# A change to a kernel

A Trainium2 kernel in raw Bass. Each change is traced through the code before it is run; then its result is given, and at the end why.

## The inputs

From the reference program:

~~~python
kernel_name = 'mk_conv_preact_d4_conv_nhwc768_r4_5d7ad4'
~~~

The reference program's inputs, by name, type and shape:

~~~text
x: float32 [8, 32, 32, 192]
L0_conv_w_qkv: float32 [192, 576]
L0_conv_b_qkv: float32 [576]
L0_conv_w_proj: float32 [192, 192]
L0_conv_b_proj: float32 [192]
L0_conv_rel_pos_h: float32 [63, 16]
L0_conv_rel_pos_w: float32 [63, 16]
L1_conv_registers: float32 [16, 192]
L1_conv_qkv_w: float32 [576, 192]
L1_conv_qkv_b: float32 [576]
L1_conv_out_w: float32 [192, 192]
L1_conv_out_b: float32 [192]
L2_conv_qkv_w: float32 [576, 192]
L2_conv_qkv_b: float32 [576]
L2_conv_proj_w: float32 [192, 192]
L2_conv_proj_b: float32 [192]
L2_conv_rel_pos_h: float32 [63, 16]
L2_conv_rel_pos_w: float32 [63, 16]
L3_conv_sin: float32 [32, 32, 16]
L3_conv_cos: float32 [32, 32, 16]
L3_conv_mask: float32 [12, 1024, 1024]
L3_conv_wq: float32 [192, 192]
L3_conv_bq: float32 [192]
L3_conv_wk: float32 [192, 192]
L3_conv_bk: float32 [192]
L3_conv_wv: float32 [192, 192]
L3_conv_bv: float32 [192]
L3_conv_lepe_w: float32 [5, 5, 1, 192]
L3_conv_lepe_b: float32 [192]
L3_conv_wo: float32 [192, 192]
L3_conv_bo: float32 [192]
~~~

## The kernel

This version passes the check below. Parts that the changes do not touch are left out, as marked.

~~~python
from contextlib import ExitStack
import numpy as np
import concourse.bass as bass
from concourse import mybir
ALU = mybir.AluOpType
ACT = mybir.ActivationFunctionType
AX = mybir.AxisListType
F32, BF16 = mybir.dt.float32, mybir.dt.bfloat16
P = 128
IMAGES, SIDE, CHANNELS, HEADS = 8, 32, 192, 12
TOKENS = SIDE * SIDE
DIM = CHANNELS // HEADS
GROUPS = 3
G = HEADS // GROUPS
HALF = CHANNELS // 2
CHUNKS = TOKENS // P
TILES = CHUNKS * G
Q = 32
BANK = 512
SCALE = float(DIM) ** -0.5
# ... lines 21 to 28 left out
def alone(eng):
    eng.nop(nofuse=True)
def need(eng, sem, value, solo=False):
    if isinstance(value, int) and value <= 0:
        return
    eng.wait_ge(sem, value)
    if solo:
        alone(eng)
def images(eng, body):
    body(0, 0, False)
    body(1, 1, False)
    with eng.Fori(1, IMAGES // 2 - 1) as p:
        body(2 * p, 0, False)
        body(2 * p + 1, 1, False)
    body(IMAGES - 2, 0, False)
    body(IMAGES - 1, 1, True)
def normalise_block(nc, sems, name, x_in, xn_out, stream_out, bias, gavg, lepe=None):
    with ExitStack() as ctx:
        def sb(n, shape):
            return ctx.enter_context(nc.sbuf_tensor(f"{name}_{n}", shape, F32))
        def sem(n):
            return sems.enter_context(nc.semaphore(f"{name}_{n}"))
        X2 = sb("x", [HALF, 2, 2, TOKENS])
        XN2 = sb("xn", [HALF, 2, 2, TOKENS])
        ST2 = sb("stream", [HALF, 2, 2, TOKENS])
# ... lines 54 to 78 left out
            wv_sb = sb("wv", [HALF, 2, CHANNELS])
            bv_sb = sb("bv", [HALF, 2])
            lw_sb = sb("lw", [HALF, 2, TAPS * TAPS])
            lb_sb = sb("lb", [HALF, 2])
            wo_sb = sb("wo", [HALF, 2, CHANNELS])
# ... lines 84 to 93 left out
        block = ctx.enter_context(nc.Block())
# ... lines 95 to 207 left out
        def _(act):
            act.wait_ge(loaded_c, 16 * consts)
            if lepe:
                act.wait_ge(pad_set, 1)
            def image(b, slot, last):
                X, ST = X2[:, slot], ST2[:, slot]
                act.wait_ge(loaded_x, 16 * b + 16)
                alone(act)
                need(act, stored_st, 16 * (b - 1), solo=True)
                nc.scalar.activation(ST[:, 0, :], X[:, 0, :], ACT.Identity, bias=bias_sb[:, 0:1])
                nc.scalar.activation(ST[:, 1, :], X[:, 1, :], ACT.Identity, bias=bias_sb[:, 1:2]).then_inc(st_ready, 1)
                if lepe:
                    act.wait_ge(v_ready, b + 1)
                    for m in range(2):
                        nc.scalar.activation(VP[:, m, 2:2 + SIDE, 2:2 + SIDE],
                                             ps_v[0:HALF, 2 * m:2 * m + 2, :].rearrange("p a (y x) -> p (a y) x", x=SIDE),
                                             ACT.Identity, bias=bv_sb[:, m:m + 1]).then_inc(v_padded, 1)
            images(act, image)
        @block.gpsimd
        def _(pool):
            nc.gpsimd.memset(power[:], -0.5).then_inc(powered, 1)
            pool.wait_ge(powered, 1)
            with pool.Fori(0, IMAGES) as b:
                pool.wait_ge(power_set, b + 1)
                nc.gpsimd.tensor_tensor(rstd[:], var[:], power[:], ALU.pow).then_inc(powered, 1)
def attend_block(nc, sems, name, kind, xn, stream, w, ident):
    rel, window, rotary = kind == "rel", kind == "window", kind == "rotary"
# ... lines 235 to 237 left out
    SLOTS = 4 if window else 2
    PROBS = 2 if rotary else 4
    PTSLOTS = 5 if rotary else 8
    UNITS = GROUPS * IMAGES
    YS = 1 if rotary else 2
    LAG = 0 if rotary else 1
    WIDTHS = [BANK, BANK] + ([P] if window else [])
    PIECES = len(WIDTHS)
    STARTS = [BANK * i for i in range(PIECES)]
    with ExitStack() as ctx:
        def sb(n, shape, dt=F32):
            return ctx.enter_context(nc.sbuf_tensor(f"{name}_{n}", shape, dt))
        def sem(n):
            return sems.enter_context(nc.semaphore(f"{name}_{n}"))
        S = ctx.enter_context(nc.psum_tensor(f"{name}_S", [P, SLOTS, KEYS], F32))
        PT = ctx.enter_context(nc.psum_tensor(f"{name}_PT", [P, 2, BANK], F32))
        O = ctx.enter_context(nc.psum_tensor(f"{name}_O", [P, BANK], F32))
        M = ctx.enter_context(nc.psum_tensor(f"{name}_M", [P, BANK], F32))
        ident_sb = sb("ident", [P, P])
        wo_sb = sb("wo", [P, CHANNELS])
        wv_sb = sb("wv", [HALF, 2, G * DIM])
        bv_sb = sb("bv", [G * DIM, 1])
        XTOK = BANK if rotary else KTOK
        X = sb("X", [HALF, 2, XTOK])
        PTS = sb("PTS", [P, PTSLOTS, KEYS])
        OSB = sb("OSB", [P, BANK])
        Y = sb("Y", [HALF, YS, BANK])
        VT = OSB[0:G * DIM, :] if rotary else sb("VT", [G * DIM, BANK])[:]
        V = sb("V", [P, 2, VC, G, DIM])
        PROB = sb("PROB", [P, PROBS, KEYS])
        nmax = sb("nmax", [P, 4])
        sums = sb("sums", [P, TILES])
        inverse = sb("inverse", [P, TILES // 2])
        KK = sb("KK", [P if rel else DIM * len(PAIRS), 2, G, KTOK], BF16)
        if rel:
# ... lines 273 to 275 left out
            QC = sb("QC", [DIM, G, TOKENS])
            RHW = sb("RHW", [2 * Q, G, TOKENS])
            RP = sb("RP", [2 * Q, PARTS, G, TOKENS], BF16)
            tab_h = sb("tab_h", [DIM, 2 * SIDE - 1])
            tab_w = sb("tab_w", [DIM, 2 * SIDE - 1])
        else:
            QQ = sb("QQ", [DIM * len(PAIRS), G, TOKENS], BF16)
        whole = sb("whole", [P, BANK])
        inverse_wide = (whole if rotary else sb("inverse_wide", [P, BANK]))[:].rearrange("p (t x) -> p t x", x=Q)
# ... lines 285 to 299 left out
        NW = len(weights)
# ... lines 301 to 308 left out
        consts_loaded = sem("consts_loaded")
        loaded = sem("loaded")
# ... lines 311 to 322 left out
        SPLIT_STEPS, REL_STEPS = 4, 3 * G if rel else 0
        UNIT_STEPS = SPLIT_STEPS * PIECES + REL_STEPS
# ... lines 325 to 328 left out
        s_ready = sem("s_ready")
        max_done = sem("max_done")
        exp_done = sem("exp_done")
        turned = sem("turned")
        evac_dve, evac_act = sem("evac_dve"), sem("evac_act")
        pv_done = sem("pv_done")
        o_out = sem("o_out")
        wo_loaded = sem("wo_loaded")
        y_stored = [sem(f"y_stored{s}") for s in range(YS)]
# ... lines 338 to 340 left out
        LOADS = NW + (3 if rotary else 1)
# ... lines 342 to 355 left out
        jobs = []
        def job(step, pe, dve=(), act=()):
            jobs.append((step, pe, list(dve), list(act)))
        def project(w_sb, rows, half):
            def run(n, par):
                cols = slice(STARTS[half], STARTS[half] + WIDTHS[half])
                if rotary:
                    cols = slice(0, BANK)
                    if half == 1:
                        nc.tensor.wait_ge(loaded_more, 16 * 3 * (n + 1))
                        alone(nc.tensor)
                for k in range(2):
                    last = nc.tensor.matmul(M[0:rows, 0:cols.stop - cols.start], w_sb[:, k, :], X[:, k, cols],
                                            start=k == 0, stop=k == 1)
                return last
            return run
# ... lines 372 to 401 left out
                    lambda par: nc.vector.tensor_scalar(whole[:], M[:], weights["bqk"][:, 0:1], None, ALU.add)])
# ... lines 403 to 462 left out
        TAIL_AT = {22: (0, 0), 24: (0, 1), 26: (0, 2)}
        TAIL_AFTER = {3: (1, 0), 4: (1, 1), 6: (1, 2)}
# ... lines 465 to 472 left out
        block = ctx.enter_context(nc.Block())
# ... lines 474 to 596 left out
            def unit(hg, b):
                n = hg * IMAGES + b + 2
                store_outputs(hg, b, 0)
                if rel:
                    split_pieces(n)
                    store_outputs(hg, b, 1)
                    split_relative(n)
                else:
                    store_outputs(hg, b, 1)
                    split_pieces(n)
# ... lines 607 to 629 left out
        def _(pe):
            def scores(u, par, tiles):
# ... lines 632 to 651 left out
                for one in todo:
                    for out_, q_, k_, *ends in one:
                        start, stop = ends or (True, True)
                        last = nc.tensor.matmul(out_, q_, k_, start=start, stop=stop)
                    last.then_inc(s_ready, 1)
            def turn(u, t):
                T = TILES * u + t
                pe.wait_ge(exp_done, T + 1)
                for h in range(TURNS):
# ... lines 661 to 666 left out
                    for j in range(4):
                        k = BANK * h + P * j
                        last = nc.tensor.transpose(PT[:, bank, P * j:P * j + P], PROB[:, t % PROBS, k:k + P], ident_sb[:])
                    last.then_inc(turned, 1)
            def output(u, par, c):
# ... lines 672 to 679 left out
                for i, (vj, j) in enumerate(blocks):
                    for g in range(G):
                        last = nc.tensor.matmul(O[Q * g:Q * g + DIM, P * (c % 4):P * (c % 4) + P], V[:, par, vj, g, :],
# ... lines 683 to 692 left out
            def tail(n, half, which, before):
                before()
                if which == 0:
                    pe.wait_ge(tail_dve, 4 * n + 2 * half + 1)
                    alone(pe)
                    for cc in range(4):
                        last = nc.tensor.matmul(M[:, P * cc:P * cc + P],
                                                inverse_wide[:, G * cc:G * cc + G, :].rearrange("p g x -> p (g x)"),
                                                ident_sb[:], start=True, stop=True)
                else:
# ... lines 703 to 707 left out
                    last = nc.tensor.matmul(M[0:HALF, :], wo_sb[:, m * HALF:(m + 1) * HALF],
                                            OSB[:], start=True, stop=True)
                last.then_inc(tail_ready, 1)
            def prologue():
                pe.wait_ge(consts_loaded, 16 * len(const))
                pe.wait_ge(w_scaled, PREPARED)
                for j in range(NJ):
                    prep(0, 0, j, (lambda j=j: prep_out(pe, 0, j - 1)) if j else (lambda: None))
            def body(u, par, first, last):
# ... lines 717 to 728 left out
                for t in range(TILES):
# ... lines 730 to 739 left out
                    if t in TAIL_AFTER and not first:
                        half, which = TAIL_AFTER[t]
# ... lines 742 to 747 left out
                    if t in TAIL_AT:
                        half, which = TAIL_AT[t]
                        tail(u, half, which, before)
                        before = lambda half=half, which=which: tail_out(pe, u, half, which)
            def epilogue():
                n = UNITS - 1
                output(n, 1, CHUNKS - 1)
                before = lambda: tail_out(pe, n, 0, 2)
                for half, which in TAIL_AFTER.values():
                    tail(n, half, which, before)
                    before = lambda half=half, which=which: tail_out(pe, n, half, which)
            pairs(pe, prologue, body, epilogue)
        @block.vector
        def _(eng):
            def scale_k(n):
                eng.wait_ge(loaded, 16 * LOADS * (n + 1))
                for ap in scaled:
                    last = nc.vector.tensor_scalar(ap, ap, SCALE, None, ALU.mult)
                last.then_inc(w_scaled, 1)
            def prep(n, par, j):
# ... lines 768 to 770 left out
                done = sum(count_dve[:j])
                for f in jobs[j][2]:
                    if f == "wait":
                        eng.wait_ge(prep_dve, PD * n + done)
# ... lines 775 to 780 left out
            def invert(n, half, split_before=0):
# ... lines 782 to 784 left out
                nc.vector.reciprocal(inverse[:], sums[:, 16 * half:16 * half + 16]).then_inc(inverted, 1)
# ... lines 786 to 788 left out
            def tail(n, half, which):
                if which:
                    return
                eng.wait_ge(o_out, 2 * n + half + 1)
                eng.wait_ge(tail_ready, 6 * n + 3 * half + 1)
                nc.vector.tensor_tensor(OSB[:], M[:], OSB[:], ALU.mult).then_inc(tail_dve, 1)
            def row_max(u, t):
                c, g = divmod(t, G)
                T = TILES * u + t
                eng.wait_ge(s_ready, T + 1)
                if rel:
                    nc.vector.tensor_reduce(nmax[:, t % 4:t % 4 + 1], S[:, t % SLOTS, :], AX.X, ALU.max,
                                            negate=True).then_inc(max_done, 1)
                    return
                need(eng, turned, TURNS * (T - PROBS + 1))
                if window:
                    add = mask_sb[:, 0 if c == 0 else 2 if c == CHUNKS - 1 else 1, :]
                else:
                    add = mask_sb[:, g, c, :]
                    if g == 0 and c % (CHUNKS // 2) == 0:
                        eng.wait_ge(mask_loaded[c // (CHUNKS // 2)], MASKS * (u + 1))
# ... lines 810 to 813 left out
            def evacuate(u, par, t):
# ... lines 815 to 817 left out
                eng.wait_ge(turned, TURNS * (TILES * u + t) + 1)
                if g == 0 or (rotary and g == 1):
                    pts_free(eng, u, par, t)
                nc.vector.tensor_copy(PTS[:, pts_slot(par, t), 0:BANK], PT[:, 0, :]).then_inc(evac_dve, 1)
            def prologue():
                nc.vector.memset(O[:], 0.0).then_inc(w_scaled, 1)
                eng.wait_ge(consts_loaded, 16 * len(const))
                if rel:
                    nc.vector.tensor_copy(KREL[:], PROB[:, 1, :]).then_inc(w_scaled, 1)
                    for p in range(2):
                        for g in range(G):
                            nc.vector.tensor_copy(KK[96:P, p, g, :], PROB[96:P, 0, :]).then_inc(w_scaled, 1)
                scale_k(0)
                for j in range(NJ):
                    prep(0, 0, j)
            def body(u, par, first, last):
# ... lines 834 to 854 left out
            def epilogue():
                n = UNITS - 1
                invert(n, 1)
                tail(n, 1, 0)
            pairs(eng, prologue, body, epilogue)
        @block.scalar
        def _(act):
# ... lines 862 to 867 left out
            def tail(n, half, which):
                if not which:
                    return
                k = 2 * half + which - 1
                act.wait_ge(tail_ready, 6 * n + 3 * half + which + 1)
                need(act, y_stored[k % YS], 16 * (4 // YS * n + k // YS))
                nc.scalar.copy(Y[:, k % YS, :], M[0:HALF, :]).then_inc(tail_act, 1)
            def exponential(u, t):
                T = TILES * u + t
                act.wait_ge(max_done, T + 1)
                if rel:
                    need(act, turned, TURNS * (T - PROBS + 1))
                src = S[:, t % SLOTS, :] if rel else PROB[:, t % PROBS, :]
                nc.scalar.activation(PROB[:, t % PROBS, :], src, ACT.Exp, bias=nmax[:, t % 4:t % 4 + 1],
                                     scale=1.0 if rel else -1.0, accum_out=sums[:, t:t + 1]).then_inc(exp_done, 1)
            def evacuate(u, par, t):
# ... lines 884 to 886 left out
                act.wait_ge(turned, TURNS * (TILES * u + t + 1))
# ... lines 888 to 890 left out
                nc.scalar.copy(PTS[:, pts_slot(par, t), k0:k0 + BANK], PT[:, 1, :]).then_inc(evac_act, 1)
            def outputs(u, half):
                act.wait_ge(pv_done, CHUNKS * u + 4 * half + 4)
                nc.scalar.copy(OSB[:], O[:]).then_inc(o_out, 1)
            def prologue():
                for j in range(NJ):
                    prep(0, 0, j)
            def body(u, par, first, last):
                exponential(u, 0)
                for t in range(TILES):
                    if t + 1 < TILES:
                        exponential(u, t + 1)
                    if t == 2 and not first:
                        outputs(u - 1, 1)
                    if t - 1 in TAIL_AFTER and not first:
                        tail(u - 1, *TAIL_AFTER[t - 1])
                    if t - 1 in job_at and not last:
                        prep(u + 1, 1 - par, job_at[t - 1])
                    if t - 1 in TAIL_AT:
                        tail(u, *TAIL_AT[t - 1])
                    if t == (20 if rotary else 18):
                        outputs(u, 0)
                    evacuate(u, par, t)
            def epilogue():
                n = UNITS - 1
                outputs(n, 1)
# ... lines 917 to 922 stand in the diff
    xn = scratch("xn_scratch")
    streams = [scratch(f"stream{i}") for i in range(3)] + [out]
    x = a["x"]
    sems = ExitStack()
    for i, kind in enumerate(("rel", "window", "rel", "rotary")):
        pre = f"L{i}_"
# ... lines 929 to 935 stand in the diff
    return w.reshape(2, HALF, -1).transpose(1, 0, 2)
def _by_group(w):
    return _halves(w).reshape(HALF, 2, GROUPS, G * DIM).transpose(2, 0, 1, 3)
def _spread_heads(w):
    z = np.zeros(w.shape[:-1] + (G, Q), w.dtype)
    z[..., 0:DIM] = w.reshape(w.shape[:-1] + (G, DIM))
    return z.reshape(w.shape[:-1] + (P,))
def _turn_pairs(w):
    return w.reshape(w.shape[:-1] + (-1, 2))[..., ::-1].reshape(w.shape)
def _layouts(inp):
    f = np.float32
    a = {}
    a["x"] = inp["x"].reshape(IMAGES, TOKENS, 2, HALF).transpose(0, 3, 2, 1)
    a["ident"] = np.eye(P, dtype=f)
# ... lines 950 to 955 left out
    wo = {0: inp["L0_conv_w_proj"], 1: inp["L1_conv_out_w"].T, 2: inp["L2_conv_proj_w"].T, 3: inp["L3_conv_wo"].T}
    bo = {0: inp["L0_conv_b_proj"], 1: inp["L1_conv_out_b"], 2: inp["L2_conv_proj_b"], 3: inp["L3_conv_bo"]}
    for i in range(4):
        if i == 3:
            (wq, wk, wv), (bq, bk, bv) = qkv[3], bias[3]
        else:
            wq, wk, wv = (qkv[i][:, n * CHANNELS:(n + 1) * CHANNELS] for n in range(3))
            bq, bk, bv = (bias[i][n * CHANNELS:(n + 1) * CHANNELS] for n in range(3))
        def by(b):
            return b.reshape(GROUPS, G * DIM)
        p = f"L{i}_"
        a[p + "wv"], a[p + "bv"] = _by_group(wv), by(bv)[:, :, None]
        a[p + "wo"] = _spread_heads(wo[i].T.reshape(CHANNELS, GROUPS, G * DIM).transpose(1, 0, 2)).transpose(0, 2, 1)
        a[p + "bo"] = bo[i].reshape(2, HALF).T
        if i in (0, 2):
            a[p + "wqk"] = np.concatenate([_by_group(wq), _by_group(wk)], axis=-1)
# ... lines 972 to 983 stand in the diff
                    a[p + "w" + n] = np.concatenate([_by_group(turned(wq)), _by_group(turned(wk))], axis=-1)
                    a[p + "b" + n] = np.concatenate([by(turned(bq)), by(turned(bk))], axis=-1)[:, :, None]
        if i == 1:
            regs = np.zeros((CHANNELS, P), f)
            regs[:, 0:REGS] = inp["L1_conv_registers"].T
            a[p + "regs"] = _halves(regs)
            mask = np.full((P, 3, KEYS_W), -1e30, f)
            for n, c, k0 in ((0, 0, 0), (1, 1, 0), (2, CHUNKS - 1, CHUNKS - 3)):
                q, k = P * c + np.arange(P), P * k0 + np.arange(3 * P)
                ok = np.ones((P, 3 * P), bool)
                for qi, ki in ((q // SIDE, k // SIDE), (q % SIDE, k % SIDE)):
                    start = np.clip(qi - WINDOW // 2, 0, SIDE - WINDOW)[:, None]
                    ok &= (ki[None, :] >= start) & (ki[None, :] < start + WINDOW)
                mask[:, n, 0:3 * P][ok] = 0
# ... lines 998 to 1020 left out
~~~

## The check

Each version is built for the chip and then run in the instruction-level simulator with its race detector on. The run must end, and the outputs must be finite and agree with the reference within bounds. A version can fail by a data race, a semaphore race, a deadlock, NaN or inf, wrong values, a read of memory that it has not written, or a refusal by the build. The simulator fills memory that was never written with NaN and refuses most reads of bytes that still belong to an earlier tile.

## Change 1, to the kernel above

~~~diff
--- before.py
+++ after.py
@@ -917,6 +917,558 @@
                 tail(n, 1, 1)
                 tail(n, 1, 2)
             pairs(act, prologue, body, epilogue)
+def attend_rel(nc, sems, name, xn, stream, w, ident):
+    UNITS = GROUPS * IMAGES
+    STEPS = 2 * CHUNKS
+    RING, PRING = 3, 4
+    AHEAD = 12
+    JOBS = {1: ("sel1", "qk0"), 2: ("inv1", "qk1"), 3: ("v",), 4: ("nm1", "wo10"), 5: ("wo11",), 6: ("rel0",),
+            8: ("rel1",), 9: ("sel0", "rel2"), 10: ("rel3",), 11: ("inv0",), 12: ("nm0", "wo00"), 13: ("wo01",)}
+    ORDER = [n for s in range(STEPS) for n in
+             [("st", s, pr, sd) for pr in range(2) for sd in range(2)] + list(JOBS.get(s, ()))]
+    AT = {n: i for i, n in enumerate(ORDER)}
+    BY_DVE = ("sel0", "sel1", "inv0", "inv1", "qk0", "qk1", "v")
+    TAIL1 = {"sel1", "inv1", "wo10", "wo11"}
+    MADE = {"qk0", "qk1", "rel0", "rel1", "rel2", "rel3"}
+    SKIP = {0: TAIL1, UNITS - 2: MADE, UNITS - 1: MADE | {"v", "nm0"}, UNITS: set(ORDER) - TAIL1}
+    START = [("qk0", 0), ("qk1", 0)] + [(f"rel{r}", 0) for r in range(4)] + [("qk0", 1), ("qk1", 1), ("v", 0)] + [
+        (f"rel{r}", 1) for r in range(4)] + [("nm0", 0)]
+    assert len(ORDER) % RING == 0
+    def kind(n):
+        return "dve" if n in BY_DVE else "act"
+    def tally(names, k):
+        return sum(k in ("pe", kind(n)) for n in names)
+    def used(u):
+        skip = SKIP.get(u, ()) if isinstance(u, int) else ()
+        return [n for n in ORDER if n not in skip]
+    def base(u, k):
+        started = tally([n for n, _ in START], k)
+        if isinstance(u, int) and u == 0:
+            return started
+        if isinstance(u, int) and u >= UNITS - 1:
+            return base(u - 1, k) + tally(used(u - 1), k)
+        return tally(ORDER, k) * u + started - tally(TAIL1, k)
+    def upto(u, n, k):
+        mine = used(u)
+        return base(u, k) + tally(mine[:mine.index(n) + 1], k)
+    def begun(n, v, k):
+        return tally([m for m, _ in START[:START.index((n, v)) + 1]], k)
+    def slot(n):
+        return AT[n] % RING
+    with ExitStack() as ctx:
+        def sb(n, shape):
+            return ctx.enter_context(nc.sbuf_tensor(f"{name}_{n}", shape, F32))
+        def sem(n):
+            return sems.enter_context(nc.semaphore(f"{name}_{n}"))
+        S = ctx.enter_context(nc.psum_tensor(f"{name}_S", [P, 2, 2, BANK], F32))
+        T = ctx.enter_context(nc.psum_tensor(f"{name}_T", [P, RING, BANK], F32))
+        O = ctx.enter_context(nc.psum_tensor(f"{name}_O", [P, BANK], F32))
+        QX = sb("QX", [P, 2, 2, 2, TOKENS])
+        KX = sb("KX", [P, 2, 2, TOKENS])
+        PROB = sb("PROB", [P, PRING, G, BANK])
+        V = sb("V", [P, 2, CHUNKS, G, 2 * DIM])
+        X = sb("X", [HALF, 2, 2, TOKENS])
+        whole = sb("whole", [P, 2, TOKENS])
+        QC = sb("QC", [DIM, G, TOKENS])
+        RL = sb("RL", [P, 4, BANK])
+        RF = sb("RF", [P, G, BANK])
+        OSB = sb("OSB", [P, BANK])
+        Y = sb("Y", [HALF, 2, BANK])
+        nmp = sb("nmp", [P, 2, 4, G, 2])
+        nm = sb("nm", [P, 2, 4, G])
+        MR = sb("MR", [G, 2, BANK])
+        inverse = sb("inverse", [P, 4 * G])
+        inverse_wide = sb("inverse_wide", [P, BANK])
+        ident_sb = sb("ident", [P, P])
+        tab_h = sb("tab_h", [DIM, 2 * SIDE - 1])
+        tab_w = sb("tab_w", [DIM, SIDE, SIDE])
+        tab_d = sb("tab_d", [DIM, SIDE, SIDE])
+        factor = sb("factor", [P, 1])
+        wqk_sb = sb("wqk", [HALF, 2, 2, P])
+        bqk_sb = sb("bqk", [P, 2, 1])
+        wv_sb = sb("wv", [HALF, 2, 2, G * DIM])
+        bv_sb = sb("bv", [P, 2, G * DIM])
+        wo_sb = sb("wo", [P, CHANNELS])
+        consts_loaded = sem("consts_loaded")
+        set_up = sem("set_up")
+        loaded = sem("loaded")
+        qc_moved = sem("qc_moved")
+        k_moved = sem("k_moved")
+        rows_moved = [sem(f"rows{h}_moved") for h in range(2)]
+        nm_moved = sem("nm_moved")
+        t_ready = sem("t_ready")
+        t_dve, t_act = sem("t_dve"), sem("t_act")
+        s_ready, s_done = sem("s_ready"), sem("s_done")
+        nm_ready = sem("nm_ready")
+        pv_done = sem("pv_done")
+        o_out = sem("o_out")
+        permuted = sem("permuted")
+        widened = sem("widened")
+        wo_loaded = sem("wo_loaded")
+        y_stored = [sem(f"y{s}_stored") for s in range(2)]
+        out_of = {"act": t_act, "dve": t_dve}
+        LOADS, ROWS = 16 * 5, 16 * 12
+        CONSTS = 16 * 5
+        SETUP = 3
+        def images(eng, body):
+            for hg in range(GROUPS):
+                first = 4 if hg == 0 else 0
+                for b in range(first):
+                    body(hg, b, b % 2)
+                with eng.Fori(first // 2, IMAGES // 2) as p:
+                    for par in range(2):
+                        body(hg, 2 * p + par, par)
+        block = ctx.enter_context(nc.Block())
+        @block.sync
+        def _(sp):
+            sp.dma_start(ident_sb[:], ident).then_inc(consts_loaded, 16)
+            sp.dma_start(tab_h[:], w["tab_h"]).then_inc(consts_loaded, 16)
+            sp.dma_start(tab_w[:], w["tab_w"]).then_inc(consts_loaded, 16)
+            for sd in range(2):
+                sp.dma_start(KX[64 * sd:64 * sd + 64].rearrange("p a b t -> p (a b) t"),
+                             w["ones"].unsqueeze(1).to_broadcast([64, 4, TOKENS])).then_inc(consts_loaded, 16)
+            def load(hg, b, par):
+                sp.dma_start(X[:, par], xn[b]).then_inc(loaded, 16)
+                sp.dma_start(wqk_sb[:, par], w["wqk"][hg]).then_inc(loaded, 16)
+                sp.dma_start(bqk_sb[:, par], w["bqk"][hg]).then_inc(loaded, 16)
+                sp.dma_start(wv_sb[:, par], w["wv"][hg]).then_inc(loaded, 16)
+                sp.dma_start(bv_sb[:, par], w["bvb"][hg]).then_inc(loaded, 16)
+            def lines(v, par, ready):
+                sp.wait_ge(t_dve, ready)
+                alone(sp)
+                for g in range(G):
+                    sp.dma_start(QC[:, g], whole[DIM * g:DIM * g + DIM, par]).then_inc(qc_moved, 16)
+            def maxima(u, par, qh, ready):
+                sp.wait_ge(t_act, ready)
+                alone(sp)
+                for g in range(G):
+                    row, cols = 64 * (g % 2) + 63, slice(qh * BANK, (qh + 1) * BANK)
+                    sp.dma_start(QX[row:row + 1, par, g // 2, :, cols],
+                                 MR[g:g + 1, qh].unsqueeze(1).to_broadcast([1, 2, BANK])).then_inc(nm_moved, 16)
+            def rows(v, par, half):
+                cols = slice(half * BANK, (half + 1) * BANK)
+                for sd in range(2):
+                    for j in range(2):
+                        sp.dma_start(QX[64 * sd:64 * sd + 16, par, :, j, cols],
+                                     RF[64 * half + 16 * j:64 * half + 16 * j + 16, sd:G:2]).then_inc(rows_moved[half], 16)
+                    for pr in range(2):
+                        sp.dma_start(QX[64 * sd + 32:64 * sd + 64, par, pr, :, cols],
+                                     RF[64 * half + 32:64 * half + 64, 2 * pr + sd].unsqueeze(1).to_broadcast([32, 2, BANK])
+                                     ).then_inc(rows_moved[half], 16)
+                    for pr in range(2):
+                        g = 2 * pr + sd
+                        sp.dma_start(QX[64 * sd + 16:64 * sd + 32, par, pr, :, cols],
+                                     whole[DIM * g:DIM * g + DIM, par, cols].unsqueeze(1).to_broadcast([DIM, 2, BANK])
+                                     ).then_inc(rows_moved[half], 16)
+            def keys(v, par):
+                for g in range(G):
+                    at = 64 * (g % 2) + 16
+                    sp.dma_start(KX[at:at + DIM, par, g // 2], whole[64 + DIM * g:64 + DIM * g + DIM, par]
+                                 ).then_inc(k_moved, 16)
+            def section(n, par, bring):
+                v, u = n - 1, n - 3
+                fixed = isinstance(n, int)
+                made, early, turned = not fixed or n <= UNITS, fixed and n <= 2, not fixed or 2 < n < UNITS + 2
+                if made:
+                    lines(v, 1 - par, begun("qk1", v, "dve") if early else upto(u, "qk1", "dve"))
+                if not early:
+                    maxima(u, 1 - par, 1, upto(u, "nm1", "act"))
+                if bring:
+                    if early:
+                        need(sp, t_dve, begun("v", 0, "dve") if n == 2 else 0)
+                    else:
+                        sp.wait_ge(t_dve, upto(u, "v", "dve"))
+                    alone(sp)
+                    bring()
+                if early and n == 2:
+                    maxima(0, 0, 0, begun("nm0", 0, "act"))
+                elif turned:
+                    maxima(n - 2, par, 0, upto(u, "nm0", "act"))
+                if made:
+                    sp.wait_ge(permuted, 16 * (v + 1))
+                    alone(sp)
+                    if not early:
+                        sp.wait_ge(t_ready, upto(u, ("st", CHUNKS - 1, 1, 1), "pe"))
+                    alone(sp)
+                    rows(v, 1 - par, 0)
+                    if not early:
+                        sp.wait_ge(t_ready, upto(u, ("st", STEPS - 1, 1, 1), "pe"))
+                        alone(sp)
+                    keys(v, 1 - par)
+                    rows(v, 1 - par, 1)
+            def image(hg, b, par):
+                n = hg * IMAGES + b
+                if isinstance(n, int) and n == 0:
+                    load(0, 0, 0)
+                else:
+                    section(n, par, lambda: load(hg, b, par))
+            images(sp, image)
+            for n in range(UNITS, UNITS + 3):
+                section(n, n % 2, None)
+        @block.gpsimd
+        def _(pool):
+            def permute(v, r, ready, wide=0):
+                pool.wait_ge(t_act, ready)
+                if r == 0:
+                    for half in range(2):
+                        need(pool, rows_moved[half], ROWS * v)
+                need(pool, widened, wide)
+                alone(pool)
+                for quad in range(4):
+                    lines = slice(32 * quad, 32 * quad + 32)
+                    if quad % 2 == 0:
+                        src = RL[lines, r].rearrange("p (i g x) -> p i g x", g=G, x=SIDE)
+                        dst = RF[lines].rearrange("p g (i x) -> p i g x", x=SIDE)[:, 4 * r:4 * r + 4]
+                    else:
+                        src = RL[lines, r].rearrange("p (x g y) -> p x g y", g=G, y=16)
+                        dst = RF[lines].rearrange("p g (y x) -> p x g y", x=SIDE)[:, 8 * r:8 * r + 8]
+                    nc.gpsimd.tensor_copy(dst, src).then_inc(permuted, 1)
+            def widen(ready, moves):
+                pool.wait_ge(t_dve, ready)
+                pool.wait_ge(permuted, moves)
+                alone(pool)
+                nc.gpsimd.tensor_copy(inverse_wide[:].rearrange("p (t x) -> p t x", x=Q),
+                                      inverse[:].unsqueeze(2).to_broadcast([P, 4 * G, Q])).then_inc(widened, 1)
+            def store(b, half, ready):
+                for m in range(2):
+                    pool.wait_ge(t_act, ready[m])
+                    alone(pool)
+                    pool.dma_start(stream[b][:, m, half * BANK:(half + 1) * BANK], Y[:, m],
+                                   accum_op=ALU.add).then_inc(y_stored[m], 16)
+            def unit(hg, b, more):
+                u = hg * IMAGES + b
+                need(pool, t_ready, upto(u, "wo11", "pe") if not isinstance(u, int) or u else 0, solo=True)
+                pool.dma_start(wo_sb[:], w["wo"][hg]).then_inc(wo_loaded, 16)
+                if more:
+                    for r in range(2):
+                        permute(u + 2, r, upto(u, f"rel{r}", "act"), 2 * u)
+                widen(upto(u, "sel0", "dve"), 16 * (u + 2) + 8 if more else 16 * UNITS)
+                if more:
+                    for r in range(2, 4):
+                        permute(u + 2, r, upto(u, f"rel{r}", "act"), 2 * u + 1)
+                store(b, 0, [upto(u, f"wo0{m}", "act") for m in range(2)])
+                widen(upto(u + 1, "sel1", "dve"), 16 * (u + 3) if more else 16 * UNITS)
+                store(b, 1, [upto(u + 1, f"wo1{m}", "act") for m in range(2)])
+            for v in range(2):
+                for r in range(4):
+                    permute(v, r, begun(f"rel{r}", v, "act"))
+            for hg in range(GROUPS):
+                last = hg == GROUPS - 1
+                if hg == 0:
+                    unit(0, 0, True)
+                with pool.Fori(int(hg == 0), IMAGES - 2 if last else IMAGES) as b:
+                    unit(hg, b, True)
+                if last:
+                    for b in range(IMAGES - 2, IMAGES):
+                        unit(hg, b, False)
+            for done in y_stored:
+                pool.wait_ge(done, 16 * 2 * UNITS)
+        def bodies(eng, prologue, body, epilogue):
+            prologue()
+            body(0, 0)
+            body(1, 1)
+            with eng.Fori(1, UNITS // 2 - 1) as p:
+                body(2 * p, 0)
+                body(2 * p + 1, 1)
+            body(UNITS - 2, 0)
+            body(UNITS - 1, 1)
+            epilogue()
+        def is_last(u):
+            return isinstance(u, int) and u == UNITS - 1
+        def maxed(u, par, s):
+            if s < STEPS - AHEAD:
+                return u, par, s + AHEAD
+            return u + 1, 1 - par, s - (STEPS - AHEAD)
+        @block.tensor
+        def _(pe):
+            def free(u, *names):
+                latest = {}
+                for n in names:
+                    v, i = u, AT[n] - RING
+                    while i < 0 or ORDER[i] not in used(v):
+                        if i < 0:
+                            v, i = u - 1, i + len(ORDER)
+                            if isinstance(u, int) and u == 0:
+                                break
+                        else:
+                            i -= RING
+                    started = isinstance(u, int) and u == 0 and v is not u
+                    for k in ("act", "dve") if started else (kind(ORDER[i]),):
+                        at = -1 if started else i - (0 if v is u else len(ORDER))
+                        if k not in latest or at > latest[k][0]:
+                            latest[k] = at, base(0, k) if started else upto(v, ORDER[i], k)
+                waits = {k: value for k, (_, value) in latest.items()}
+                for k, value in waits.items():
+                    pe.wait_ge(out_of[k], value)
+            def transposed(u, par, s, pr):
+                qh, kc = divmod(s, CHUNKS)
+                free(u, ("st", s, pr, 0), ("st", s, pr, 1))
+                if pr == 0 and kc == 0:
+                    pe.wait_ge(nm_moved, 64 * (2 * u + qh + 1))
+                alone(pe)
+                for sd in range(2):
+                    lines = slice(64 * sd, 64 * sd + 64)
+                    nc.tensor.matmul(T[:, slot(("st", s, pr, sd))], KX[lines, par, pr, P * kc:P * kc + P],
+                                     QX[lines, par, pr, kc // 4, qh * BANK:(qh + 1) * BANK],
+                                     start=True, stop=True).then_inc(t_ready, 1)
+            def straight(w_, par, m, pr):
+                c, kh = divmod(m, 2)
+                need(pe, s_done, 32 * w_ + 2 * m + pr - 1)
+                if pr == 0 and m == 0:
+                    pe.wait_ge(k_moved, 64 * (w_ + 1))
+                if pr == 0 and m % 8 == 0:
+                    pe.wait_ge(rows_moved[m // 8], ROWS * (w_ + 1))
+                alone(pe)
+                for sd in range(2):
+                    lines = slice(64 * sd, 64 * sd + 64)
+                    nc.tensor.matmul(S[:, pr, sd], QX[lines, par, pr, kh, P * c:P * c + P],
+                                     KX[lines, par, pr, kh * BANK:(kh + 1) * BANK],
+                                     start=True, stop=True).then_inc(s_ready, 1)
+            def values(u, par, s):
+                qh, kc = divmod(s, CHUNKS)
+                pe.wait_ge(t_act, upto(u, ("st", s, 1, 1), "act"))
+                if kc == 0:
+                    need(pe, o_out, 2 * u + qh)
+                alone(pe)
+                for g in range(G):
+                    last = nc.tensor.matmul(O[Q * g:Q * g + Q], V[:, par, kc, g], PROB[:, s % PRING, g],
+                                            start=kc == 0, stop=kc == CHUNKS - 1)
+                last.then_inc(pv_done, 1)
+            def project(v, par, half, to):
+                pe.wait_ge(loaded, LOADS * (v + 1))
+                alone(pe)
+                for k in range(2):
+                    last = nc.tensor.matmul(T[:, to], wqk_sb[:, par, k], X[:, par, k, half * BANK:(half + 1) * BANK],
+                                            start=k == 0, stop=k == 1)
+                last.then_inc(t_ready, 1)
+            def project_v(par, to):
+                alone(pe)
+                for kc in range(CHUNKS):
+                    for k in range(2):
+                        last = nc.tensor.matmul(T[:, to, 64 * kc:64 * kc + 64], X[:, par, k, P * kc:P * kc + P],
+                                                wv_sb[:, par, k], start=k == 0, stop=k == 1)
+                last.then_inc(t_ready, 1)
+            def relative(v, r, to):
+                pe.wait_ge(qc_moved, 64 * (v + 1))
+                alone(pe)
+                for a in range(8):
+                    for half in range(2):
+                        x = 8 * r + a
+                        at = 64 * half
+                        last = nc.tensor.matmul(T[at + 32:at + 64, to, 64 * a:64 * a + 64], tab_d[:, x],
+                                                QC[:, :, half * BANK + x:(half + 1) * BANK:SIDE], start=True, stop=True)
+                        if a < 4:
+                            i = 16 * half + 4 * r + a
+                            nc.tensor.matmul(T[at:at + 32, to, P * a:P * a + P],
+                                             tab_h[:, SIDE - 1 - i:2 * SIDE - 1 - i],
+                                             QC[:, :, SIDE * i:SIDE * i + SIDE], start=True, stop=True)
+                last.then_inc(t_ready, 1)
+            def turn_max(u, qh, to):
+                pe.wait_ge(nm_ready, 2 * u + qh + 1)
+                alone(pe)
+                for c in range(4):
+                    last = nc.tensor.matmul(T[0:G, to, P * c:P * c + P], nm[:, qh, c], ident_sb[:], start=True, stop=True)
+                last.then_inc(t_ready, 1)
+            def tail(u, half, which, to, ready):
+                if which == "sel":
+                    pe.wait_ge(o_out, 2 * u + half + 1)
+                    alone(pe)
+                    for c in range(4):
+                        last = nc.tensor.matmul(T[:, to, G * c:G * c + G], OSB[:, P * c:P * c + P],
+                                                ident_sb[:, DIM:P:Q], start=True, stop=True)
+                elif which == "inv":
+                    pe.wait_ge(widened, 2 * u + half + 1)
+                    alone(pe)
+                    for c in range(4):
+                        last = nc.tensor.matmul(T[:, to, P * c:P * c + P], inverse_wide[:, P * c:P * c + P], ident_sb[:],
+                                                start=True, stop=True)
+                else:
+                    m = int(which[2])
+                    if m == 0:
+                        pe.wait_ge(t_dve, ready)
+                        pe.wait_ge(wo_loaded, 16 * (u + 1))
+                    alone(pe)
+                    last = nc.tensor.matmul(T[0:HALF, to], wo_sb[:, m * HALF:(m + 1) * HALF], OSB[:], start=True, stop=True)
+                last.then_inc(t_ready, 1)
+            def job(u, par, n):
+                if n not in used(u):
+                    return
+                free(u, n)
+                to = slot(n)
+                if n[:2] == "qk":
+                    project(u + 2, par, int(n[2]), to)
+                elif n == "v":
+                    project_v(1 - par, to)
+                elif n[:3] == "rel":
+                    relative(u + 2, int(n[3]), to)
+                elif n == "nm1":
+                    turn_max(u, 1, to)
+                elif n == "nm0":
+                    turn_max(u + 1, 0, to)
+                else:
+                    half = int(n[-2] if n[:2] == "wo" else n[-1])
+                    which = "wo" + n[-1] if n[:2] == "wo" else n[:3]
+                    tail(u - half, half, which, to, upto(u, f"inv{half}", "dve") if which == "wo0" else None)
+            def prologue():
+                pe.wait_ge(consts_loaded, CONSTS)
+                pe.wait_ge(set_up, SETUP)
+                alone(pe)
+                for i, (n, v) in enumerate(START):
+                    to = (i + 1) % RING
+                    if i >= RING:
+                        back = START[i - RING]
+                        pe.wait_ge(out_of[kind(back[0])], begun(*back, kind(back[0])))
+                    if n == "nm0":
+                        for m in range(8):
+                            for pr in range(2):
+                                straight(0, 0, m, pr)
+                        turn_max(0, 0, to)
+                    elif n == "v":
+                        project_v(0, to)
+                    elif n[:2] == "qk":
+                        project(v, v, int(n[2]), to)
+                    else:
+                        relative(v, int(n[3]), to)
+                for m in range(8, AHEAD):
+                    for pr in range(2):
+                        straight(0, 0, m, pr)
+            def body(u, par):
+                for s in range(STEPS):
+                    w_, wpar, m = maxed(u, par, s)
+                    for pr in range(2):
+                        transposed(u, par, s, pr)
+                        if not (is_last(u) and s >= STEPS - AHEAD):
+                            straight(w_, wpar, m, pr)
+                    if s:
+                        values(u, par, s - 1)
+                    elif not isinstance(u, int) or u:
+                        values(u - 1, 1 - par, STEPS - 1)
+                    for n in JOBS.get(s, ()):
+                        job(u, par, n)
+            def epilogue():
+                values(UNITS - 1, 1, STEPS - 1)
+                for n in ("sel1", "inv1", "wo10", "wo11"):
+                    job(UNITS, 0, n)
+            bodies(pe, prologue, body, epilogue)
+        @block.vector
+        def _(eng):
+            def row_max(w_, m, pr):
+                c, kh = divmod(m, 2)
+                qh, c = divmod(c, 4)
+                eng.wait_ge(s_ready, 64 * w_ + 4 * m + 2 * pr + 2)
+                nc.vector.tensor_reduce(nmp[:, qh, c, 2 * pr:2 * pr + 2, kh], S[:, pr], AX.X, ALU.max).then_inc(s_done, 1)
+            def combine(w_, qh):
+                eng.wait_ge(s_done, 32 * w_ + 16 * (qh + 1))
+                nc.vector.tensor_reduce(nm[:, qh], nmp[:, qh], AX.X, ALU.max, negate=True).then_inc(nm_ready, 1)
+            def take(n, to, ready, v, par, tail):
+                eng.wait_ge(t_ready, ready)
+                if n[:2] == "qk":
+                    half = int(n[2])
+                    alone(eng)
+                    ins = nc.vector.tensor_scalar(whole[:, par, half * BANK:(half + 1) * BANK], T[:, to],
+                                                  bqk_sb[:, par, 0:1], factor[:, 0:1], ALU.add, ALU.mult)
+                elif n == "v":
+                    need(eng, pv_done, STEPS * (v - 1))
+                    alone(eng)
+                    ins = nc.vector.tensor_tensor(
+                        V[:, par, :, :, 0:DIM], T[:, to].rearrange("p (c g d) -> p c g d", g=G, d=DIM),
+                        bv_sb[:, par].rearrange("p (g d) -> p g d", d=DIM).unsqueeze(1).to_broadcast([P, CHUNKS, G, DIM]),
+                        ALU.add)
+                elif n[:3] == "sel":
+                    need(eng, widened, tail, solo=True)
+                    ins = nc.vector.reciprocal(inverse[:], T[:, to, 0:4 * G])
+                else:
+                    alone(eng)
+                    ins = nc.vector.tensor_tensor(OSB[:], T[:, to], OSB[:], ALU.mult)
+                ins.then_inc(t_dve, 1)
+            def prologue():
+                nc.vector.memset(factor[0:64], 1.0)
+                nc.vector.memset(factor[64:P], SCALE).then_inc(set_up, 1)
+                nc.vector.memset(V[:, :, :, :, DIM:2 * DIM], 1.0).then_inc(set_up, 1)
+                eng.wait_ge(consts_loaded, CONSTS)
+                nc.vector.tensor_tensor(tab_d[:], tab_w[:], tab_w[:, :, SIDE - 1:SIDE].to_broadcast([DIM, SIDE, SIDE]),
+                                        ALU.subtract).then_inc(set_up, 1)
+                eng.wait_ge(set_up, SETUP)
+                alone(eng)
+                for i, (n, v) in enumerate(START):
+                    if n == "nm0":
+                        for m in range(8):
+                            for pr in range(2):
+                                row_max(0, m, pr)
+                        combine(0, 0)
+                    elif kind(n) == "dve":
+                        take(n, (i + 1) % RING, begun(n, v, "pe"), v, v, 0)
+                for m in range(8, AHEAD):
+                    for pr in range(2):
+                        row_max(0, m, pr)
+            def jobs(u, par, names):
+                for n in names:
+                    if n in used(u) and kind(n) == "dve":
+                        tail = 2 * u + (0 if n[-1] == "0" else -1)
+                        v, vpar = (u + 1, 1 - par) if n == "v" else (u + 2, par)
+                        take(n, slot(n), upto(u, n, "pe"), v, vpar, tail)
+            def body(u, par):
+                for s in range(STEPS):
+                    w_, _, m = maxed(u, par, s)
+                    if not (is_last(u) and s >= STEPS - AHEAD):
+                        for pr in range(2):
+                            row_max(w_, m, pr)
+                        if m % 8 == 7:
+                            combine(w_, m // 8)
+                    jobs(u, par, JOBS.get(s, ()))
+            def epilogue():
+                jobs(UNITS, 0, ("sel1", "inv1"))
+            bodies(eng, prologue, body, epilogue)
+        @block.scalar
+        def _(act):
+            def exponential(u, s, pr, sd):
+                act.wait_ge(t_ready, upto(u, ("st", s, pr, sd), "pe"))
+                if pr == 0 and sd == 0:
+                    need(act, pv_done, STEPS * u + s - PRING + 1, solo=True)
+                nc.scalar.activation(PROB[:, s % PRING, 2 * pr + sd], T[:, slot(("st", s, pr, sd))], ACT.Exp
+                                     ).then_inc(t_act, 1)
+            def outputs(u, half):
+                act.wait_ge(pv_done, STEPS * u + CHUNKS * (half + 1))
+                if half:
+                    act.wait_ge(t_ready, upto(u, "wo01", "pe"))
+                elif not isinstance(u, int) or u:
+                    act.wait_ge(t_ready, upto(u, "wo11", "pe"))
+                alone(act)
+                nc.scalar.copy(OSB[:], O[:]).then_inc(o_out, 1)
+            def take(n, to, ready, v, stores):
+                act.wait_ge(t_ready, ready)
+                if n[:3] == "rel":
+                    need(act, permuted, 16 * v, solo=True)
+                    ins = nc.scalar.copy(RL[:, int(n[3])], T[:, to])
+                elif n[:2] == "nm":
+                    ins = nc.scalar.copy(MR[:, int(n[2])], T[0:G, to])
+                else:
+                    m = int(n[3])
+                    need(act, y_stored[m], 16 * stores, solo=True)
+                    ins = nc.scalar.copy(Y[:, m], T[0:HALF, to])
+                ins.then_inc(t_act, 1)
+            def prologue():
+                for i, (n, v) in enumerate(START):
+                    if kind(n) == "act":
+                        take(n, (i + 1) % RING, begun(n, v, "pe"), v, 0)
+            def jobs(u, names):
+                for n in names:
+                    if n in used(u) and kind(n) == "act":
+                        take(n, slot(n), upto(u, n, "pe"), u + 2, 2 * u - (n[:3] == "wo1"))
+            def body(u, par):
+                for s in range(STEPS):
+                    for pr in range(2):
+                        for sd in range(2):
+                            exponential(u, s, pr, sd)
+                    if s == 0 and (not isinstance(u, int) or u):
+                        outputs(u - 1, 1)
+                    if s == CHUNKS:
+                        outputs(u, 0)
+                    jobs(u, JOBS.get(s, ()))
+            def epilogue():
+                outputs(UNITS - 1, 1)
+                jobs(UNITS, ("wo10", "wo11"))
+            bodies(act, prologue, body, epilogue)
 def program(nc, a, out):
     def scratch(n):
         return nc.dram_tensor(n, (IMAGES, HALF, 2, TOKENS), F32).ap()
@@ -929,7 +1481,10 @@
         w = {n[3:]: ap for n, ap in a.items() if n.startswith(pre)}
         lepe = {"wv": w["wv_all"], "bv": w["bv_all"], "lw": w["lw"], "lb": w["lb"], "wo": w["wo_all"]} if i == 3 else None
         normalise_block(nc, sems, f"n{i}", x, xn, streams[i], w["bo"], a["gavg"], lepe)
-        attend_block(nc, sems, f"a{i}", kind, xn, streams[i], w, a["ident"])
+        if kind == "rel":
+            attend_rel(nc, sems, f"a{i}", xn, streams[i], w, a["ident"])
+        else:
+            attend_block(nc, sems, f"a{i}", kind, xn, streams[i], w, a["ident"])
         x = streams[i]
     sems.close()
 def _halves(w):
@@ -972,12 +1527,13 @@
             a[p + "bqk"] = np.concatenate([by(bq), by(bk)], axis=-1)[:, :, None]
             rh = inp[f"L{i}_conv_rel_pos_h"][::-1].T
             rw = inp[f"L{i}_conv_rel_pos_w"][::-1].T
-            a[p + "tab_h"], a[p + "tab_w"] = rh, rw
+            a[p + "tab_h"] = rh
+            a[p + "tab_w"] = np.stack([rw[:, SIDE - 1 - x:2 * SIDE - 1 - x] for x in range(SIDE)], axis=1)
+            a[p + "bvb"] = np.broadcast_to(by(bv)[:, None, :], (GROUPS, P, G * DIM))
             key, line = np.arange(TOKENS)[None, :], np.arange(Q)[:, None]
-            by_row, by_col = (key // SIDE == line).astype(f), (key % SIDE == line).astype(f)
-            a[p + "ones"] = np.concatenate([np.zeros((96, TOKENS), f),
-                                            (key // SIDE % DIM == line % DIM).astype(f)])
-            a[p + "ones_rel"] = np.concatenate([by_col, by_col, by_col, by_row])
+            a[p + "ones"] = np.concatenate([(key // SIDE % DIM == line[0:DIM]).astype(f), np.zeros((DIM, TOKENS), f),
+                                            (key % SIDE == line).astype(f)])
+            a[p + "ones"][63] = 1.0
         else:
             for n, turned in (("qk", lambda t: t), ("qkr", _turn_pairs)):
                 if n == "qk" or i == 3:
~~~

### Trace

1. The hunks.
- Hunk 1 adds `attend_rel`: PSUM `S` (4 banks), `T` (3), `O` (1), 26 SBUF tensors, new semaphores and five engine programs driven by `ORDER`, `START` and `upto`.
- Hunk 2 sends layers 0 and 2 to it.
- Hunk 3 reshapes `tab_w` to [16,32,32], adds `bvb`, makes `ones` [64,1024] with row 63 set to 1, and drops `ones_rel`.

2. Space. PSUM is 4+3+1 = 8 banks. SBUF bytes per partition: QX 32768, PROB 32768, KX, X and QC 16384 each, V, whole, RL and RF 8192 each, Y, MR, tab_w and tab_d 4096 each, the rest 9672. The total is 173,512, far below 208 KiB. `ORDER` has 64+17 = 81 names, so the `% RING` assert holds.

3. Counters. `base(1)` is started + full − `TAIL1`, which matches `SKIP[0]`. Does a symbolic `u` ignore a skip?
- PE's loop covers u = 2..21 and SP's covers u = n−3 ≤ 20. Neither range has skips.
- Pool's last loop reaches `upto(22, ...)` for `sel1`, `wo10` and `wo11` with the unskipped list. `sel1` is the first DVE name. The skipped `qk` names count for DVE only, and the `rel` names come after `wo11`, so the ACT counts are unchanged.

4. The `T` ring. `("st",s,1,1)` has the slot of `("st",s,0,0)`, three names back, and `free` waits on `t_act` for that exponential. At u=0 it waits `base(0,k)` on both consumers, which covers `START`. For the epilogue `sel1` (index 8) the walk is 5, 2, −1, then index 80 of unit 23. The Trainium skill page "PSUM — Partial Sum Buffer" warns that different row tiles must not write one bank at once. Here the sd=0 and sd=1 matmuls of one pair go to consecutive slots of `T`, or to `S[:, pr, sd]`, always separate banks.

5. `S`. Reduce (m,pr) brings `s_done` to 32w+2m+pr+1. The previous reduce of the same pr gives two less, which is the value `straight` waits for. `s_ready` after both matmuls is 64w+4m+2pr+2, as awaited. `nmp[:,0]` is rewritten at s=4 of unit w, behind matmuls that follow PE's `nm_ready` wait at s=12 of unit w−1. `nmp[:,1]` is rewritten at s=12, after the wait at s=4.

6. Is QX fully written before `straight` reads it? `rows` fills lines 0–16 for both j, 16–32 and 32–64, for each sd and pr. That is 12 DMAs, matching `ROWS`. PE waits `rows_moved[0]` at m=0 and `rows_moved[1]` at m=8. KX comes from `ones`, then `keys` (`k_moved`). RL is written whole: quadrants 1 and 3 by 8×64 columns, quadrants 0 and 2 by 4×128.

7. Row 63. `tab_d[:, x, 31]` is 0, so `rows` puts 0 there, and `straight` yields scores shifted by a per-query constant. `maxima` then writes −max. Its path is `s_done`, `nm_ready`, `t_ready`, `t_act`, so it follows every `straight` read of that half. The next `rows` on that parity waits `t_ready` for st(7,1,1) or st(15,1,1). The Trainium skill page "TensorE: Matmul & The Clock Gate" states that matmuls end in program order, so the earlier reads are over. The shift cancels in the softmax.

8. Shared DMA semaphores. The Trainium skill page "DMA: Bandwidth & Descriptors" warns that a later DMA can fill a count.
- `loaded`: load 1 follows `lines(0)`, which waits for `qk1` of image 0. Load u+3 follows the `v` job of unit u, after PE's wait for 80(u+3).
- `nm_moved`: the waits sit at s=0 and s=8, and the next batches are released at s=4 and s=12.
- `rows_moved[1]`: PE's first wait for 192 comes after `nm0`, so `rows(1,…,1)` may already be issued. SP first waits `permuted` ≥ 32, and Pool waited for 192 before `permute(1,0)`. Only the first batch can reach 192.
- `wo_loaded`: the reload waits for `wo11` on PE.

9. Overwrites. Load u+3 has the parity that `project_v(1-par)` reads, and it waits for that DVE add. `whole[:, par]` is rewritten at s=1, after PE's waits on `qc_moved`, `k_moved` and `rows_moved` for the same parity in the previous unit. QC waits for `qk1`, which follows the previous `rel3`. V waits `pv_done` ≥ 16u. RL waits `permuted` ≥ 16v, RF waits 192v. PROB waits 16u+s−3, the count after `values(s−4)`.

10. Tail. `outputs(u−1,1)` at s=0 needs `pv_done` 16u, which PE gives in step 0. `values(u,0)` and `sel1` then wait `o_out` 2u. `sel1` needs `widened` 2u−1 and `sel0` needs 2u, and both match Pool's two widens per unit. The OSB copies wait for `wo01` or `wo11`. `y_stored` waits are 2u−1 and 2u stores. Those waits also order the three accumulating stores into one stream region, eight units apart.

11. A cycle? Pool's order is `wo11` (s=5), `rel0` (6), `rel1` (8), `sel0` (9), `rel2` (9), `rel3` (10), `wo0m` (12, 13), then the next `sel1`. SP's order is `qk1` (2), `nm1` (4), `v` (3), `nm0` (12), `permuted`, st 15. PE needs QC at s=6, −max at s=8 and the next s=0, and keys at the next s=4. Every need is released at an earlier step. In the prologue `nm0` needs only section 1. Sections 24, 25 and 26 give `maxima` (21,1), (22,0), (22,1), (23,0), (23,1), ending at 64×48.

12. Accumulation. `values` uses one quadrant per g with `start` at kc=0, so the four groups are independent. `project_v` closes each two-matmul group before the next `start`. All other new matmuls except `project`'s pair are single.

13. Values. `tab_h[:, 31−i+k]` of the reversed table is entry 31+i−k. RF lines 16j..16j+16 pair with `key // SIDE % DIM` for key half j = kc//4. `factor` scales only lines 64–128, the keys. V's ones columns put the sums in O lines 16+32g, which `ident_sb[:, DIM:P:Q]` selects. `_spread_heads` zeroes those lines of `wo`.

14. Operands. Pool touches only SBUF, at starts 0, 32, 64 and 96, and the accumulating DMA is issued from Pool. Each DVE instruction has at most one PSUM input. Both pointer scalars are fp32. `memset(factor[0:64])` has no increment of its own, but it precedes two incrementing instructions in DVE's FIFO, and `set_up` ≥ 3 is awaited before use.

15. Weighing. No printed line gives a fault that is certain. The riskiest new access is the double use of QX row 63, written by `rows` and by `maxima`. It is closed by SP's `t_act` wait in `maxima`, by `pe.wait_ge(nm_moved, 64 * (2 * u + qh + 1))` and by SP's `t_ready` waits before `rows`. What remains is the builder's handling of the strided and broadcast patterns, and the unflagged `factor` memset. The version should pass.

Verdict before the run: it passes the check (chance of passing: 70 in 100).

### Result

The version passed the check. It also gave the right result on a Trainium2 chip.

## Why change 1 passed

A near version failed with a data race:

~~~text
PsumBankConflict: PSUM bank conflict (core 0): PE WRITE(a0_T) and the earlier Activation READ(a0_T) both use PSUM bank 5, partitions 0-31, and nothing orders them: the earlier instruction is Activation instruction #33 and engine PE is only synchronized with Activation instructions through #32.
Prior Instruction I-6373 : ACT Activation wait:S[a0_t_ready]>=22 out=[dt.float32@a0_PROB_set+3584:[[8192, 128], [1, 512]]] in=[dt.float32@a0_T_set+512:[[1536, 128], [1, 512]], 0, 1, 0] func=ActivationFunctionType.Exp  update:S[a0_t_act]++1
[cut]
~~~

From that version to this one (the hunks that bear on the fault; 3 others are left out):

~~~diff
--- before.py
+++ after.py
@@ -1181,26 +1183,20 @@
         def _(pe):
             def free(u, *names):
-                waits = {}
+                latest = {}
                 for n in names:
-                    mine = used(u)
-                    i = AT[n] - RING
-                    while i >= 0 and ORDER[i] not in mine:
-                        i -= RING
-                    if i >= 0:
-                        k = kind(ORDER[i])
-                        waits[k] = upto(u, ORDER[i], k)
-                    elif isinstance(u, int) and u == 0:
-                        for k in ("act", "dve"):
-                            waits.setdefault(k, base(0, k))
-                    else:
-                        back = used(u - 1)
-                        i += len(ORDER)
-                        while ORDER[i] not in back:
+                    v, i = u, AT[n] - RING
+                    while i < 0 or ORDER[i] not in used(v):
+                        if i < 0:
+                            v, i = u - 1, i + len(ORDER)
+                            if isinstance(u, int) and u == 0:
+                                break
+                        else:
                             i -= RING
-                        k = kind(ORDER[i])
-                        if k not in waits:
-                            waits[k] = upto(u - 1, ORDER[i], k)
-                        else:
-                            waits[k] = upto(u - 1, ORDER[i], k)
+                    started = isinstance(u, int) and u == 0 and v is not u
+                    for k in ("act", "dve") if started else (kind(ORDER[i]),):
+                        at = -1 if started else i - (0 if v is u else len(ORDER))
+                        if k not in latest or at > latest[k][0]:
+                            latest[k] = at, base(0, k) if started else upto(v, ORDER[i], k)
+                waits = {k: value for k, (_, value) in latest.items()}
                 for k, value in waits.items():
                     pe.wait_ge(out_of[k], value)
~~~

The most fragile place is the three-bank ring `T` when one `free` call covers two names and `SKIP` has removed a job. In `ORDER`, `("st",2,0,0)` and `("st",2,0,1)` are indices 10 and 11. At u=0 the first walks back to index 7, `("st",1,1,1)`. The second meets `sel1` at index 8, which is skipped, and lands on index 5. Both readers are ScalarE, with `t_act` values 17 and 15.

The near version's `waits[k] = upto(u, ORDER[i], k)` let the second name overwrite the first, so PE waited for 15. The `qk0` job had already brought it to 16, one short, as the message's #32 against #33 says. The message names that read: `t_ready>=22` is 14 `START` jobs plus 8, so index 7. `T` offset 512 is slot 1, bank 5, and `PROB` offset 3584 is s=1, g=3. The PE write is cut from the message. In `ORDER` the next write to slot 1 after index 7 is the index-10 matmul.

This version keeps the later reader per engine with `if k not in latest or at > latest[k][0]`, so PE waits for 17. The rule comes from the message: two engines must not use the same bank and partitions with nothing ordering them.

The trace in hindsight. Step 4 came nearest but never ran a two-name `free` across a skipped job, where `at > latest[k][0]` decides. Step 15 ranked QX row 63 as riskiest instead.

False words:
- Step 9, `qc_moved` waited "for the same parity in the previous unit": image u's wait is in unit u−2, from `relative(u + 2, ...)`.
- Step 11, "`nm0` needs only section 1": PE first runs image 1's `rel` jobs, which need `qc_moved` 128 from section 2.
- Step 14, "two incrementing instructions": three `set_up` increments follow that memset.

The result settles step 15's doubts: the strided and broadcast patterns built, and the unflagged `factor` memset raised no race.

To carry over. When a helper computes one wait per semaphore for several ring slots at once and some trips skip jobs, run it by hand on a skipping trip and check that it keeps the largest value per semaphore, not the last one computed.
